# A change to a kernel

A Trainium2 kernel in raw Bass. Each change is traced through the code before it is run; then its result is given, and at the end why.

## The inputs

From the reference program:

~~~python
kernel_name = 'mk_gnn_preln_d4_gnn_r32_7e534f'
~~~

The reference program's inputs, by name, type and shape:

~~~text
x: float32 [3125, 128]
src: int32 [50000]
dst: int32 [50000]
edge_attr_32: float32 [50000, 32]
edge_attr_64: float32 [50000, 64]
edge_type_5: int32 [50000]
node_type_3: int32 [3125]
L0_gnn_We: float32 [3, 64, 128]
L0_gnn_be: float32 [3, 128]
L0_gnn_W1: float32 [3, 128, 128]
L0_gnn_b1: float32 [3, 128]
L0_gnn_W2: float32 [3, 128, 128]
L0_gnn_b2: float32 [3, 128]
L0_gnn_gamma: float32 [3, 128]
L0_gnn_beta: float32 [3, 128]
L1_gnn_WQ: float32 [5, 128, 128]
L1_gnn_WK: float32 [5, 128, 128]
L1_gnn_WV: float32 [5, 128, 128]
L1_gnn_a_vec: float32 [256]
L2_gnn_W_Q: float32 [3, 8, 16, 16]
L2_gnn_W_K: float32 [3, 8, 16, 16]
L2_gnn_W_V: float32 [3, 8, 16, 16]
L2_gnn_W_edge: float32 [5, 8, 16, 16]
L2_gnn_mu: float32 [8, 5]
L2_gnn_W_out: float32 [128, 128]
L2_gnn_b_out: float32 [128]
L2_gnn_ln1_g: float32 [128]
L2_gnn_ln1_b: float32 [128]
L2_gnn_W1: float32 [128, 512]
L2_gnn_b1: float32 [512]
L2_gnn_W2: float32 [512, 128]
L2_gnn_b2: float32 [128]
L2_gnn_ln2_g: float32 [128]
L2_gnn_ln2_b: float32 [128]
L3_gnn_W1: float32 [128, 288]
L3_gnn_b1: float32 [128]
L3_gnn_W2: float32 [128, 128]
L3_gnn_b2: float32 [128]
L3_gnn_Wu: float32 [128, 128]
L3_gnn_bu: float32 [128]
L3_gnn_gamma: float32 [128]
L3_gnn_beta: float32 [128]
~~~

## The kernel

This version passes the check below. Parts that the changes do not touch are left out, as marked.

~~~python
from contextlib import ExitStack
import numpy as np
import concourse.bass as bass
from concourse import mybir
F32 = mybir.dt.float32
I32 = mybir.dt.int32
BF16 = mybir.dt.bfloat16
U8 = mybir.dt.uint8
ALU = mybir.AluOpType
ACT = mybir.ActivationFunctionType
DVE, PE = mybir.EngineType.DVE, mybir.EngineType.PE
AX = mybir.AxisListType.X
P = 128
N, E, D = 3125, 50000, 128
NBLK = (N + P - 1) // P
NPAD = NBLK * P
LASTROWS = N - (NBLK - 1) * P
EA, EB = 64, 32
NREL, NTYPE, NHEAD = 5, 3, 8
HD = D // NHEAD
FF = 4 * D
EP, EC = 125, 400
B = 4
NT = -(-((E + NBLK * (P - 1)) // P) // (2 * B)) * 2 * B
NB = NT // B
REC = EA + EB + 4
SC = 8
# ... lines 28 to 34 stand in the diff
GT = NT // NG4
NCODE = NBLK * NREL
T1W = D + 4
EAB = EA + EB
W2N = D + NHEAD
LN_EPS = 1e-5
BIG = 1e30
def build(nc, a, out):
    ctx = ExitStack()
    with ctx:
        def sb(name, shape, dt=F32):
            return ctx.enter_context(nc.sbuf_tensor(name, shape, dt))
        def sem(name):
            return ctx.enter_context(nc.semaphore(name))
        def dram(name, shape, dt=F32):
            return nc.dram_tensor(name, shape, dt, kind="Internal").ap()
        rec = dram("slot_records", [NT * P + SPARE, REC])
        eat = dram("edge_attr_T", [NB, EAB, B * P])
# ... lines 53 to 58 stand in the diff
        ident = sb("ident", [P, P])
        iota_n = sb("iota_n", [P, P])
        ones = sb("ones", [P, P])
        tri = sb("tri", [P, P])
        dl = sb("dl", [P, NT])
        et = sb("et", [P, NT])
        idx1 = sb("idx1", [P, NT + B], I32)
        idx5 = sb("idx5", [P, NT + B], I32)
        nb = sb("nb", [P, NT], I32)
        score = sb("score", [P, NT * NHEAD])
        X = sb("X", [P, NBLK, D])
        HA = sb("HA", [P, NBLK * (D + W2N)])
        H, AG = HA[:, 0:NPAD].rearrange("p (b d) -> p b d", b=NBLK), HA[:, NPAD:NBLK * (D + W2N)]
        MX = sb("MX", [P, NBLK, NHEAD])
        last = sb("last", [P, NBLK], I32)
        iota_b = sb("iota_b", [P, P], BF16)
        dlb = sb("dlb", [P, NT], BF16)
        TY = sb("TY", [P, NT, NREL], BF16)
        KP = sb("KP", [P, 3, NCODE], BF16)
        QP = sb("QP", [P, NBLK, 3, NREL], BF16)
        MR = sb("MR", [P, NBLK, 2 * NREL])
        MRP = sb("MRP", [P, NBLK, 2, 3, NREL], BF16)
        arena = sb("arena", [P, 5 * NPAD])
        ring = sb("ring", [P, 4, B, T1W])
# ... lines 83 to 100 left out
        col = sb("col", [P, 16])
        b2row = sb("b2row", [1, D])
        ps = ctx.enter_context(nc.psum_tensor("ps", [P, 8, 512], F32))
        aren = arena[:, :]
        T = [aren[:, i * NPAD:(i + 1) * NPAD] for i in range(5)]
        slotr = sb("slotr", [P, 2, SC], I32)
        joined = sem("joined")
        dve_ch = sem("dve_chain")
        pn_full, pn_free = sem("node_psum_full"), sem("node_psum_free")
        ln_var, ln_std = sem("variance_ready"), sem("deviation_ready")
        w_in = sem("weights_in")
        t_out = sem("table_out")
        pool_go, pe_go = (sem(f"{e}_waits_passed") for e in ("pool", "pe"))
        rows_rdy, vals_rdy = sem("rel_rows_ready"), sem("key_rows_ready")
        rows_out = [sem(f"rel_rows_out{h}") for h in range(2)]
        keys_out = [sem(f"key_rows_out{h}") for h in range(2)]
        rows_ch = sem("records_chain")
        rank_sem, trs_sem = sem("places_chain"), sem("tr_score_chain")
        x_pad = sem("x_padding")
        bn_done = sem("feature_statistics")
        onehot_tr = sem("onehot_for_turning")
        relv_ps = sem("rel_vectors_in_psum")
        dve_made, pe_made, act_made = sem("dve_made"), sem("pe_made"), sem("act_made")
        (slot_fields, ends_set, kq_set, sc_set, seg_in, seg_set, gm_set, comb_in, mr_set, elu_in) = range(1, 11)
# ... lines 125 to 131 stand in the diff
        weight_set, vt_ps = sem("att_weight_set"), sem("value_rows_in_psum")
        nt_ps, nt_free = sem("node_terms_in_psum"), sem("node_terms_taken")
        STAGES = (["slots", "records"]
                  + [f"{n}{l}" for l in range(3) for n in ("weights", "gine", "sumT", "hiddenT", "outT", "out", "norm")]
                  + ["rel_weights", "rel_T", "rel_vectors", "rel_out"]
                  + ["tr_clear", "tr_weights", "tr_masked", "tr_T", "tr_keysT", "tr_qv", "tr_keys", "tr_values",
                     "trA", "tr_zero", "trB", "tr_mean", "tr_meanT", "tr_mixT", "tr_mix", "tr_norm1", "tr_norm1T",
                     "tr_hiddenT", "tr_ffT", "tr_ff", "tr_out"]
                  + ["mp_weights", "mp_T", "mp_node", "mp_table", "mp", "mp_sumT", "mp_msgT", "mp_updT", "mp_upd",
                     "mp_out"])
        class Join:
            def __init__(self, eng):
                self.eng, self.n = eng, 0
            def to(self, stage):
                upto = STAGES.index(stage) + 1
                assert upto > self.n, stage
                while self.n < upto:
                    self.n += 1
                    self.eng.drain()
                    self.eng.sem_inc(joined, 1)
                    self.eng.wait_ge(joined, 5 * self.n)
        class Chain:
            def __init__(self, eng, s):
                self.eng, self.s, self.n, self.base = eng, s, 0, 0
            def __call__(self, ins):
                self.n += 1
                ins.then_inc(self.s, 1)
                self.eng.wait_ge(self.s, self.base + self.n)
            def loop(self, start, stop, body, step=1):
# ... lines 161 to 164 left out
                with self.eng.Fori(start + step, stop, step) as i:
# ... lines 166 to 169 left out
        class Steps:
            def __init__(self, eng, s, per):
                self.eng, self.s, self.per, self.m = eng, s, per, per
            def start(self, n):
                assert self.m == self.per, (self.m, self.per)
                self.base, self.m = n * self.per, 0
            def step(self, ins):
                self.m += 1
                ins.then_inc(self.s, 1)
            def done(self):
                self.eng.wait_ge(self.s, self.base + self.m)
        class Batch:
            def __init__(self, r, s, of=0):
                self.r, self.s, self.of = r, s, of
                self.k = r * 4 + s
                self.n = r * 4 + (s + of * NB)
                self.h, self.s4 = s % 2, s % 4
                self.i = r * 2 + (s // 2 + of * (NB // 2))
                self.u = r + (s // 4 + of * (NB // 4))
            def back(self, lag):
                return Batch(self.r, self.s - lag, self.of)
            def has(self, lag):
                return not isinstance(self.k, int) or self.k >= lag
            def real(self):
# ... lines 194 to 202 stand in the diff
                while parts:
                    parts = [part for part in parts if next(part, "ended") != "ended"]
            for k in range(4 * lead):
                turn(k // 4, k % 4)
            with eng.Fori(lead, NB // 4) as r:
                for s in range(4):
                    turn(r, s)
            for k in range(NB, NB + deep):
                turn(k // 4, k % 4)
        def halves(eng, body, n):
            for i in range(2):
                for h in range(2):
                    body(i, h, 2 * i + h)
            with eng.Fori(2, n // 2) as i:
                for h in range(2):
                    body(i, h, i * 2 + h)
        def late(k, n):
            return not isinstance(k, int) or k >= n
        def blocks_of(eng, which, t):
            _, values = nc.values_load_multi_w_load_instructions(
                nb[0:1, bass.ds(t.k * B, B)], engines=[which], min_val=0, max_val=NBLK - 1,
                skip_runtime_bounds_check_because="nb counts the blocks that end at or before a tile, cut at NBLK - 1")
            return values
        class Sems:
            def __init__(self, p, *names, gath=False, ea=False):
                self.of = {n: sem(f"{p}_{n}") for n in names}
                self.gath = [sem(f"{p}_gathered{h}") for h in range(4)] if gath else None
                self.ea = [sem(f"{p}_attr_in{h}") for h in range(2)] if ea else None
            def __getitem__(self, name):
                return self.of[name]
        qg = Sems("gine", "edge", "onehot", "added", "relu", "sums", "acc", gath=True, ea=True)
        qm = Sems("max", "onehot", "turned", "onehotT", "node", "scores", "rows", "rows_sb", "scanned",
                  "back", "picked", "sums", "acc", "ch_scan", "ch_acc", gath=True)
        ql = Sems("look", "onehotT", "node", "picked", "q_copied")
        qs2 = Sems("seg", "onehot", "sums", "copied")
        qa = Sems("att", "onehotT", "node", "picked", "chain", "logits", "exp", "onehot", "sums", gath=True)
        qt = Sems("trB", "onehot", "turned", "onehotT", "node", "logits", "exp", "messages", "sums", "acc",
                  gath=True)
        qp = Sems("mp", "onehot", "turned", "onehotT", "node", "added", "relu", "sums", "acc", gath=True, ea=True)
        qs = Sems("sort", "chain", "keys", "spread", "perm", "moved", "attr_sb", "fields")
        fill_out, cst, cst2 = sem("records_filled"), sem("constants"), sem("index_constants")
        el_in = sem("edge_list_in")
        cnt_rdy, cnt_ps = sem("counts_ready"), sem("counts_in_psum")
        mask_set, moved_by = sem("block_masks_set"), sem("ranks_moved")
        att_in = [sem(f"attr_rows_in{h}") for h in range(2)]
        rec_rdy = sem("records_built")
        scat = [sem(f"records_scattered{h}") for h in range(2)]
        rin = [sem(f"records_in{h}") for h in range(4)]
        rout = [sem(f"attr_T_out{h}") for h in range(2)]
        fin = sem("result_out")
# ... lines 253 to 260 left out
        recb = T[2][:, 0:2 * SC * REC].rearrange("p (h c r) -> p h c r", h=2, c=SC)
        recin = T[3][:, 0:4 * B * REC].rearrange("p (h c r) -> p h c r", h=4, c=B)
        fillb = msg[:, :, :, :].rearrange("p a b d -> p (a b d)")[:, 0:FILL * REC].rearrange("p (s r) -> p s r", r=REC)
        keyT = T[4][:, 0:2 * B * P].rearrange("p (h b d) -> p h b d", h=2, b=B)
        perm = T[4][:, 2 * B * P:4 * B * P].rearrange("p (h b d) -> p h b d", h=2, b=B)
        eato = T[1][0:EAB, 0:2 * B * P].rearrange("p (h c) -> p h c", h=2)
        iota_p, iota_pi = pcol[:, 0:1], pcol[:, 1:2].bitcast(I32)
        cnt, prefix, tot, nt_f = (stat[:, q, 0:NBLK] for q in range(4))
        wend, wst, off = (small[:, 0, 0:NBLK], small[:, 1, 0:NBLK], small3[:, 0, 0:NBLK])
        nt_i = small2[:, 0, 0:NBLK].bitcast(I32)
        SK, PW = score[:, 0:NT], score[:, NT:2 * NT]
        XL = AG[:, 0:NPAD].rearrange("p (b d) -> p b d", b=NBLK)
        Qn = XL
        agg2 = AG[:, :].rearrange("p (b w) -> p b w", b=NBLK)
        agg3 = AG[:, 0:NBLK * (D + 1)].rearrange("p (b w) -> p b w", b=NBLK)
        S_, KE, CODE = (score[:, q * NT:(q + 1) * NT] for q in range(3))
        ENDE = score[:, 3 * NT:3 * NT + NT // 2].bitcast(BF16)
        NEK = score[0:GT, 1456:1456 + NG4 * (P + 1)].rearrange("p (g s) -> p g s", g=NG4)
        RST = score[0:GT, 1972:1972 + NG4 * P]
        RB = score[:, 2484:2484 + NT]
        row16 = T[1][0:GT, 0:512].bitcast(BF16).rearrange("p (w g s) -> p w g s", w=2, g=NG4)
        keyR = T[1][0:GT, 512:1024]
        relw = aren[:, NPAD:NPAD + 2 * NREL * D]
        vrow = aren[:, 4480:4480 + 2 * NREL * D].rearrange("p (h c) -> p h c", h=2)
# ... lines 285 to 291 stand in the diff
        FDP = aren[:, 11416:12664].bitcast(BF16).rearrange("p (i w t) -> p i w t", i=3, w=2)
        FDR = aren[:, 12664:12664 + 2 * NT].rearrange("p (w t) -> p w t", w=2)
        NM = aren[:, 9360:15600].rearrange("p (c t) -> p c t", t=NT)
        FD = aren[:, 0:2 * NREL * NT].rearrange("p (c t) -> p c t", t=NT)
        srow = oh[:, :, :, :].rearrange("p a b d -> p (a b d)").bitcast(BF16).rearrange("p (s w c) -> p s w c", s=4, w=2)
        ohb = oh[:, 0:2].rearrange("p a b d -> p (a b d)").bitcast(BF16).rearrange("p (s j d) -> p s j d", s=4, j=B)
        oT = ohT[:, :, :, :].rearrange("p a b d -> p (a b d)").bitcast(BF16).rearrange("p (h w c) -> p h w c", h=2, w=2)
        drow = ear[:, :, :].rearrange("p a c -> p (a c)").bitcast(BF16).rearrange("p (s c) -> p s c", s=4)
        junk = msg[:, 0:2].rearrange("p h j w -> p h j w")[:, :, :, 0:NCODE]
        psf = ps[:, :, :].rearrange("p b c -> p (b c)")
        relsum = psf[:, 0:NPAD].rearrange("p (b d) -> p b d", b=NBLK)
        T3 = [t.rearrange("p (b d) -> p b d", b=NBLK) for t in T]
        WK_o, WE = 768, score[:, 0:NREL * D]
        WQV = wt[:, 0:NTYPE * 2 * D].rearrange("p (t c) -> p t c", t=NTYPE)
        WKb = wt[:, WK_o:WK_o + NTYPE * D].rearrange("p (t c) -> p t c", t=NTYPE)
        WEb = WE.rearrange("p (t c) -> p t c", t=NREL)
        ntype_i = small2[:, 1, 0:NBLK].bitcast(I32)
        ntype_f = small3[:, 1, 0:NBLK]
        muv = small[:, 0, 0:NHEAD * NREL]
        ohx = T[0][:, 0:2 * B * P].rearrange("p (h b d) -> p h b d", h=2, b=B)
        kwb = T[0][:, 0:2 * NREL * D].rearrange("p (h c) -> p h c", h=2)
        def per_block(v):
            return v.unsqueeze(2).to_broadcast([P, NBLK, D])
        def per_feature(v):
            return v.unsqueeze(1).to_broadcast([P, NBLK, D])
        block = ctx.enter_context(nc.Block())
        @block.sync
        def _(sp):
# ... lines 320 to 350 left out
            def rows_in(i, h, k):
                if late(k, 2):
                    sp.wait_ge(scat[h], i * (16 * SC))
                sp.dma_start(recb[0:EP, h, :, 0:EA], e64[:, bass.ds(k * SC, SC), :]).then_inc(att_in[h], 16)
                sp.dma_start(recb[0:EP, h, :, EA:EA + EB], e32[:, bass.ds(k * SC, SC), :]).then_inc(att_in[h], 16)
# ... lines 356 to 360 left out
            for l in range(3):
# ... lines 362 to 373 left out
                def slots_in(t):
                    if t.late(4):
                        sp.wait_ge(qs["moved"], t.n - 3)
                    sp.dma_start(recin[:, t.s4], rt[:, bass.ds(t.k * B, B), :]).then_inc(rin[t.s4], 16)
                def attrs(t):
                    if t.late(2):
                        sp.wait_ge(qg["edge"], t.n - 1)
                    if l == 0:
                        sp.wait_ge(rout[t.h], t.i * 16 + 16)
                    sp.dma_start(ear[0:EA, t.h, :], eat[bass.ds(t.k, 1), 0:EA, :].rearrange("a p c -> p (a c)")).then_inc(qg.ea[t.h], 16)
                if l == 1:
                    sp.wait_ge(act_made, src_rows)
                    sp.dma_start(slotrow.rearrange("w (g p) s -> p w g s", g=NG4)[:, 0], row16[:, 0]).then_inc(rowsd_out, 16)
                    sp.dma_start(slotrow.rearrange("w (g p) s -> p w g s", g=NG4)[:, 1], row16[:, 1]).then_inc(rowsd_out, 16)
                run(sp, [(0, slots_in), (5, attrs)] if l == 0 else [(0, attrs)], l)
                if l == 1:
                    sp.wait_ge(rowsd_out, 32)
                join.to(f"norm{l}")
            for r in range(NREL):
                load(wt[:, r * D:(r + 1) * D], a["L1_gnn_WV"][r])
                load(relw[:, r * D:(r + 1) * D], a["WKT"][r])
                load(relw[:, (NREL + r) * D:(NREL + r + 1) * D], a["WQT"][r])
            column(0, a["L1_gnn_a_vec"][D:2 * D])
            column(1, a["L1_gnn_a_vec"][0:D])
            landed()
            join.to("rel_vectors")
            t1v = tab1.rearrange("(b p r) w -> b p (r w)", p=P, r=NREL)
            for b in range(NBLK):
                sp.wait_ge(rows_rdy, b + 1)
# ... lines 403 to 408 stand in the diff
                load(WQV[s, :, h * HD:(h + 1) * HD], a["L2_gnn_W_Q"][:, h].rearrange("t d f -> d t f"))
                load(WQV[s, :, D + h * HD:D + (h + 1) * HD], a["L2_gnn_W_V"][:, h].rearrange("t d f -> d t f"))
                load(WKb[s, :, s], a["L2_gnn_W_K"][:, h].rearrange("t d f -> d t f"))
                load(WEb[s, :, s], a["L2_gnn_W_edge"][:, h].rearrange("t d f -> d t f"))
            load(muv, a["L2_gnn_mu"].rearrange("h r -> (h r)").rearrange("(a c) -> a c", a=1).to_broadcast([P, NHEAD * NREL]))
            load(ntype_i[:, 0:NBLK - 1], a["node_type_3"][0:(NBLK - 1) * P].rearrange("(b p) -> p b", p=P),
                 allow_slow_non_contiguous=True)
            load(ntype_i[0:LASTROWS, NBLK - 1:NBLK], a["node_type_3"][(NBLK - 1) * P:N].rearrange("(p a) -> p a", a=1))
            landed()
            join.to("tr_qv")
            t2v = tab2k.rearrange("(b p r) w -> b p (r w)", p=P, r=NREL)
            for b in range(NBLK):
                sp.wait_ge(vals_rdy, 2 * (b + 1))
                sp.dma_start(t2v[b], kwb[:, b % 2, :]).then_inc(keys_out[b % 2], 16)
            sp.wait_ge(keys_out[0], 16 * 13)
            sp.wait_ge(keys_out[1], 16 * 12)
            table(tab2v, T3[4], 4)
            join.to("trB")
            load(wt[:, 0:D], a["L2_gnn_W_out"])
            load(wt[:, D:D + FF], a["L2_gnn_W1"])
            load(wt[:, D + FF:D + 2 * FF].rearrange("p (c n) -> p c n", c=4), a["L2_gnn_W2"].rearrange("(c p) n -> p c n", p=P))
            column(0, a["L2_gnn_b_out"])
            for c in range(4):
                column(1 + c, a["L2_gnn_b1"][c * P:(c + 1) * P])
# ... lines 433 to 455 left out
            def attrs3(t):
                if t.late(2):
                    sp.wait_ge(qp["node"], t.n - 1)
                sp.dma_start(ear[0:EB, t.h, :], eat[bass.ds(t.k, 1), EA:EAB, :].rearrange("a p c -> p (a c)")).then_inc(qp.ea[t.h], 16)
            run(sp, [(0, attrs3)])
# ... lines 461 to 466 left out
        def _(pool):
            join = Join(pool)
            pool.memset(ones[:, :], 1.0).then_inc(cst, 1)
            pool.iota(idx5[:, 0:NT], pattern=[[1, NT]], base=0, channel_multiplier=0).then_inc(cst, 1)
# ... lines 471 to 483 left out
            join.to("slots")
            def scatter(i, h, k):
                pool.wait_ge(rec_rdy, k + 1)
                pool.sem_inc(pool_go, 1)
                for c in range(SC):
                    pool.indirect_dma_start(
                        out=rec[:, :], out_offset=bass.IndirectOffsetOnAxis(ap=slotr[:, h, c:c + 1], axis=0),
                        in_=recb[:, h, c, :], in_offset=None).then_inc(scat[h], 16)
            halves(pool, scatter, EC // SC)
            def gathers(q, free, table, width, idx, of=0, first=False):
                for k in range(NB):
                    n = k + of * NB
                    if first:
                        pool.wait_ge(qs["fields"], 4 * k + 4)
                    if n >= 4:
                        pool.wait_ge(q[free], n - 3)
                    for j in range(B):
                        pool.indirect_dma_start(
                            out=ring[:, k % 4, j, 0:width], out_offset=None, in_=table[:, :],
                            in_offset=bass.IndirectOffsetOnAxis(ap=idx[:, k * B + j:k * B + j + 1], axis=0)).then_inc(q.gath[k % 4], 16)
            for l in range(3):
                join.to(f"weights{l}")
                gathers(qg, "added", tab0, D, idx1, l, l == 0)
            join.to("rel_vectors")
# ... lines 508 to 523 stand in the diff
            gathers(qt, "messages", tab2v, D, idx1)
            join.to("mp_table")
            gathers(qp, "added", tab3, D, idx1)
            join.to("mp_out")
        @block.vector
        def _(dve):
            join = Join(dve)
            ch = Chain(dve, dve_ch)
            V = nc.vector
            norms = [0]
            def tt(o, x, y, op):
                return V.tensor_tensor(o, x, y, op)
            def norm(src, dst, relu=False, gb=False):
                for _ in norm_parts(src, dst, relu, gb):
                    pass
            def norm_parts(src, dst, relu=False, gb=False):
                for b in range(NBLK):
                    V.bn_stats(lnst[:, b, :], src[:, b, :]).then_inc(bn_done, 1)
                dve.wait_ge(bn_done, NBLK * (norms[0] + 1))
                m0, v0, m1, v1 = (lnst[:, :, c] for c in (1, 2, 4, 5))
                mean, var, gap = (stat[:, q, 0:NBLK] for q in (0, 1, 2))
                yield
                ch(tt(mean, m0, m1, ALU.add))
                ch(tt(gap, m0, m1, ALU.subtract))
                ch(tt(var, v0, v1, ALU.add))
# ... lines 549 to 569 left out
            ch(V.tensor_copy(iota_t, idx5[:, 0:NT]))
            ch(V.tensor_copy(iota_n[:, :], idx5[:, 0:P]))
            ch(V.tensor_copy(iota_b[:, :], idx5[:, 0:P]))
# ... lines 573 to 579 left out
            ch(V.memset(idx5[:, :], 0))
# ... lines 581 to 617 left out
            def build_rows(i, h, k):
                dve.wait_ge(att_in[h], i * 32 + 32)
                if late(k, 2):
                    dve.wait_ge(scat[h], i * (16 * SC))
                V.tensor_scalar(slotr[0:EP, h, :], slot[:, bass.ds(k * SC, SC)], 0.0, None, ALU.add).then_inc(rows_ch, 1)
                V.tensor_scalar(recb[0:EP, h, :, EA + EB:REC], fields[:, bass.ds(k * SC, SC), :], 0.0, None,
# ... lines 624 to 649 left out
            def onehot(made, used, buf, t, count):
                depth = buf.shape[1]
                n = count(t)
                if late(n, depth):
                    dve.wait_ge(used, n - (depth - 1))
                if made is qg["onehot"] and t.of == 0:
                    dve.wait_ge(qs["fields"], t.n * 4 + 4)
                tt(buf[:, t.s4 % depth], iota_n[:, :].unsqueeze(1).to_broadcast([P, B, P]),
                   dl[:, bass.ds(t.k * B, B)].unsqueeze(2).to_broadcast([P, B, P]), ALU.is_equal).then_inc(made, 1)
# ... lines 659 to 664 left out
            def accumulate(q, t, dst, src, op=ALU.add):
                blocks = blocks_of(dve, DVE, t)
                for j in range(B):
                    if t.late(1) or j:
# ... lines 669 to 672 left out
            def into(agg, w):
                return lambda b: agg[:, bass.ds(b, 1), 0:w].rearrange("p a w -> p (a w)")
# ... lines 675 to 677 left out
            def sort_keys(t):
# ... lines 679 to 682 left out
                if t.late(4):
# ... lines 684 to 691 left out
            def sort_places(t):
# ... lines 693 to 700 left out
                if t.late(2):
# ... lines 702 to 704 left out
            def sort_fields(t):
                dve.wait_ge(qs["moved"], t.n + 1)
                f = ps[:, 5, t.h * 64:t.h * 64 + 4 * B].rearrange("p (j c) -> p j c", j=B)
                for dst, c in ((idx1, 0), (dl, 1), (et, 2), (idx5, 3)):
                    V.tensor_scalar(dst[:, bass.ds(t.k * B, B)], f[:, :, c], 0.0, None, ALU.add).then_inc(qs["fields"], 1)
            def acc_gine(t):
                dve.wait_ge(qg["sums"], t.n + 1)
                yield from accumulate(qg, t, into(XL, D), lambda j: ps[:, 2 + t.h, j * P:(j + 1) * P])
            def add_gine(t):
                dve.wait_ge(qg.gath[t.s4], t.u * (16 * B) + 16 * B)
                dve.wait_ge(qg["edge"], t.n + 1)
                if t.late(2):
                    dve.wait_ge(qg["relu"], t.n - 1)
                tt(mraw[:, t.h], ps[:, t.h, :].rearrange("p (j d) -> p j d", j=B), ring[:, t.s4, :, 0:D], ALU.add).then_inc(qg["added"], 1)
# ... lines 719 to 733 left out
            for l in range(3):
# ... lines 735 to 737 left out
                one = onehots(qg["onehot"], qg["sums"], oh)
                if l == 0:
                    run(dve, [(3, sort_fields), (0, sort_keys), (10, acc_gine), (7, add_gine), (1, sort_places), (7, one)], l)
                else:
                    run(dve, [(3, acc_gine), (0, one), (1, add_gine)], l)
                dve.wait_ge(qg["acc"], NB * B * (l + 1))
# ... lines 744 to 772 left out
            def lookup_onehots(t):
                dve.wait_ge(srin[t.s4], t.u * 16 + 16)
                if t.late(2):
                    dve.wait_ge(ql["node"], t.n - 1)
                V.tensor_scalar(oT[:, t.h], srow[:, t.s4], iota_p, None, ALU.is_equal).then_inc(ql["onehotT"], 1)
            def pick_k(t):
                dve.wait_ge(ql["node"], t.n + 1)
                if t.late(1):
                    dve.wait_ge(ql["picked"], t.n * B)
                for j in range(B):
                    V.scalar_tensor_tensor(junk[:, t.h, j, :], iota_n[:, 0:NCODE], CODE[:, bass.ds(t.k * B + j, 1)],
                                           ps[:, 5 + t.h, j * NCODE:(j + 1) * NCODE], ALU.is_equal, ALU.mult,
                                           accum_out=KE[:, bass.ds(t.k * B + j, 1)]).then_inc(ql["picked"], 1)
            run(dve, [(3, pick_k), (1, lookup_onehots)])
            dve.wait_ge(ql["picked"], NB * B)
            dve.wait_ge(ql["q_copied"], NB)
# ... lines 789 to 817 left out
            def segment_onehots(t):
                if t.late(4):
                    dve.wait_ge(qs2["sums"], t.n - 3)
                tt(ohb[:, t.s4], iota_b[:, :].unsqueeze(1).to_broadcast([P, B, P]),
                   dlb[:, bass.ds(t.k * B, B)].unsqueeze(2).to_broadcast([P, B, P]), ALU.is_equal).then_inc(qs2["onehot"], 1)
            def segment_parts(t):
                dve.wait_ge(qs2["sums"], t.n + 1)
                V.reduce_sum(NM[:, :, bass.ds(t.k * B, B)].rearrange("p c j -> p j c"),
                             ps[:, 3 + t.h, 0:B * 9 * NREL].rearrange("p (j i c) -> p j c i", j=B, i=3), AX).then_inc(qs2["copied"], 1)
            run(dve, [(2, segment_parts), (0, segment_onehots)])
            dve.wait_ge(qs2["copied"], NB)
# ... lines 829 to 844 left out
            for b0 in range(0, NBLK, 5):
# ... lines 846 to 848 left out
                for i in range(5):
                    ch(V.tensor_copy(MR[:, b0 + i, :], FD[:, :, bass.ds(at[i], 1)].rearrange("p c a -> p (c a)")))
# ... lines 851 to 855 left out
            def dst_onehots(t):
                dve.wait_ge(drin[t.s4], t.u * 16 + 16)
                if t.late(2):
                    dve.wait_ge(qa["node"], t.n - 1)
                V.tensor_scalar(oT[:, t.h, 0], drow[:, t.s4], iota_p, None, ALU.is_equal).then_inc(qa["onehotT"], 1)
            ch_w = Steps(dve, qa["chain"], 4)
            def logits(t):
                ch_w.start(t.n)
                dve.wait_ge(qa["node"], t.n + 1)
                got = ps[:, 7, 0:B * 6 * NREL].rearrange("p (j c r) -> p j c r", j=B, c=6)
                pick = mraw[:, t.h].rearrange("p j d -> p (j d)")[:, 0:B * 6 * NREL]
                own = TY[:, bass.ds(t.k * B, B), :].unsqueeze(2).to_broadcast([P, B, 6, NREL])
# ... lines 868 to 871 left out
                dve.sem_inc(qa["picked"], 1)
# ... lines 873 to 876 left out
                ch_w.step(tt(x, S_[:, bass.ds(t.k * B, B)], m, ALU.subtract))
# ... lines 878 to 882 left out
                dve.sem_inc(qa["logits"], 1)
            def weighted_onehots(t):
                dve.wait_ge(qa["exp"], t.n + 1)
# ... lines 886 to 889 left out
                if t.late(4):
                    dve.wait_ge(qa["sums"], t.n - 3)
                for j in range(B):
                    ins = V.tensor_scalar(oh[:, t.s4, j, :], iota_n[:, :], dl[:, bass.ds(t.k * B + j, 1)], w[:, j:j + 1],
                                          ALU.is_equal, ALU.mult)
                ins.then_inc(qa["onehot"], 1)
            run(dve, [(5, weighted_onehots), (3, logits), (1, dst_onehots)])
# ... lines 897 to 907 left out
            def scan_max(n):
                def body(t):
# ... lines 910 to 914 left out
                    if t.late(2):
# ... lines 916 to 930 left out
            def acc_max(n):
                def body(t):
                    ch_acc.start(t.n)
                    dve.wait_ge(qm["sums"], t.n + 1)
# ... lines 935 to 946 left out
            def acc_pair(q, agg, w):
                def body(t):
                    dve.wait_ge(q["sums"], t.n + 1)
# ... lines 950 to 976 left out
            def tr_score(t):
                ch_tr.start(t.k)
                s = small3[:, t.s4, 0:B * NHEAD]
                if t.late(4):
                    dve.wait_ge(qm["rows"], t.n - 3)
                ch_tr.step(V.tensor_scalar(small3[:, t.s4, 32:64].rearrange("p (j g) -> p j g", j=B),
                                      dl[:, bass.ds(t.k * B, B)].unsqueeze(2).to_broadcast([P, B, NHEAD]), 0.0, None, ALU.add))
                yield
                ch_tr.done()
                dve.wait_ge(qm.gath[t.s4], t.u * (16 * B) + 16 * B)
                dve.wait_ge(qm["node"], t.k + 1)
                ch_tr.step(tt(mraw[:, t.h], ps[:, 2 + t.h, :].rearrange("p (j d) -> p j d", j=B), ring[:, t.s4, :, 0:D], ALU.mult))
# ... lines 989 to 994 left out
                ch_tr.step(V.tensor_scalar(score[:, bass.ds(t.k * (B * NHEAD), B * NHEAD)], s, 0.0, None, ALU.add))
                yield
                ch_tr.done()
            run(dve, [(11, acc_max(NHEAD)), (4, tr_score), (7, scan_max(NHEAD)), (7, onehots(qm["onehot"], qm["sums"], oh)),
                      (0, onehots(onehot_tr, qm["turned"], ohx, lambda t: t.k))])
            dve.wait_ge(qm["acc"], NB * B)
# ... lines 1001 to 1003 left out
            def tr_logit(t):
                dve.wait_ge(qt["node"], t.n + 1)
                if t.late(4):
                    dve.wait_ge(qt["exp"], t.n - 3)
                tt(small3[:, t.s4, 0:B * NHEAD], score[:, bass.ds(t.k * (B * NHEAD), B * NHEAD)],
                   ps[:, 2 + t.h, 0:B * NHEAD], ALU.subtract).then_inc(qt["logits"], 1)
            def tr_message(t):
                dve.wait_ge(qt["exp"], t.n + 1)
                dve.wait_ge(qt.gath[t.s4], t.u * (16 * B) + 16 * B)
                for j in range(B):
                    ins = tt(msg[:, t.s4, j, 0:D].rearrange("p (g d) -> p g d", g=NHEAD),
                             ring[:, t.s4, j, 0:D].rearrange("p (g d) -> p g d", g=NHEAD),
                             msg[:, t.s4, j, D:W2N].unsqueeze(2).to_broadcast([P, NHEAD, HD]), ALU.mult)
                ins.then_inc(qt["messages"], 1)
            run(dve, [(5, acc_pair(qt, agg2, W2N)), (3, tr_message), (2, tr_logit), (0, onehots(qt["onehot"], qt["sums"], oh))])
            dve.wait_ge(qt["acc"], NB * B)
# ... lines 1020 to 1049 left out
            def mp_add(t):
                dve.wait_ge(qp.gath[t.s4], t.u * (16 * B) + 16 * B)
                dve.wait_ge(qp["node"], t.n + 1)
                if t.late(2):
                    dve.wait_ge(qp["relu"], t.n - 1)
                tt(mraw[:, t.h], ps[:, 2 + t.h, :].rearrange("p (j d) -> p j d", j=B), ring[:, t.s4, :, 0:D], ALU.add).then_inc(qp["added"], 1)
            run(dve, [(4, acc_pair(qp, agg3, D + 1)), (2, mp_add), (0, onehots(qp["onehot"], qp["sums"], oh))])
            dve.wait_ge(qp["acc"], NB * B)
# ... lines 1058 to 1063 left out
        def _(act):
# ... lines 1065 to 1091 left out
            def relu(q):
                def body(t):
                    act.wait_ge(q["added"], t.n + 1)
                    if t.late(4):
                        act.wait_ge(q["sums"], t.n - 3)
                    A.activation(msg[:, t.s4, :, 0:D], mraw[:, t.h], ACT.Relu).then_inc(q["relu"], 1)
                return body
            def attrs_out(t):
                act.wait_ge(qs["moved"], t.n + 1)
                if t.late(2):
# ... lines 1102 to 1104 left out
                act.dma_start(eat[bass.ds(t.k, 1), :, :].rearrange("a p c -> p (a c)"), eato[:, t.h, :]).then_inc(rout[t.h], 16)
# ... lines 1106 to 1112 left out
            for l in range(3):
# ... lines 1114 to 1116 left out
                if l == 0:
                    run(act, [(3, attrs_out), (8, relu(qg))], l)
                    for h in range(2):
                        act.wait_ge(rout[h], 16 * (NB // 2))
                else:
                    run(act, [(2, relu(qg))], l)
# ... lines 1123 to 1140 left out
                act.wait_ge(vt_ps, b + 1)
                s = 2 * (b % 2)
                A.activation(vrow[:, b % 2, 0:512], ps[:, s, :], ACT.Copy)
                A.activation(vrow[:, b % 2, 512:NREL * D], ps[:, s + 1, 0:D], ACT.Copy).then_inc(rows_rdy, 1)
            def lookup_rows_in(t):
                if t.late(4):
                    act.wait_ge(ql["onehotT"], t.n - 3)
                act.dma_start(srow[:, t.s4], slotrow[:, bass.ds(t.k * B, B), :].rearrange("w t s -> w (t s)").unsqueeze(0)
                              .to_broadcast([P, 2, B * P])).then_inc(srin[t.s4], 16)
            def q_copied(t):
                act.wait_ge(ql["node"], t.n + 1)
                A.activation(QE[:, bass.ds(t.k * B, B), :, :].rearrange("p j i r -> p j (i r)"),
                             ps[:, 4 + 3 * t.h, 0:B * 3 * NREL].rearrange("p (j c) -> p j c", j=B), ACT.Copy).then_inc(ql["q_copied"], 1)
            run(act, [(0, lookup_rows_in), (3, q_copied)])
            act.wait_ge(dve_made, seg_in)
            A.activation(XR, XR, ACT.Exp).then_inc(act_made, 1)
            act.wait_ge(dve_made, comb_in)
            A.activation(NM[:, 0:NREL, :], NM[:, 0:NREL, :], ACT.Exp)
            A.activation(NM[:, 2 * NREL:3 * NREL, :], NM[:, 2 * NREL:3 * NREL, :], ACT.Exp).then_inc(act_made, 1)
            def att_in(t):
                if t.late(4):
                    act.wait_ge(qa["onehotT"], t.n - 3)
                act.dma_start(drow[:, t.s4], slotrow[1:2, bass.ds(t.k * B, B), :].rearrange("w t s -> w (t s)")
                              .to_broadcast([P, B * P])).then_inc(drin[t.s4], 16)
# ... lines 1165 to 1171 stand in the diff
            def onehotT(q, count):
                def body(t):
                    n = count(t)
                    act.wait_ge(q["turned"], n + 1)
                    if t.has(2):
                        act.wait_ge(q["node"], n - 1)
                    A.activation(ohT[:, t.h], ps[:, t.h, :].rearrange("p (j d) -> p j d", j=B), ACT.Copy).then_inc(q["onehotT"], 1)
                return body
            def score_rows(n):
                def body(t):
                    act.wait_ge(qm["rows"], t.n + 1)
                    if t.late(2):
                        act.wait_ge(qm["scanned"], t.n - 1)
                    A.activation(tz[0:B * n, t.h, :], ps[0:B * n, 4 + t.h, 0:2 * P], ACT.Copy).then_inc(qm["rows_sb"], 1)
                return body
            join.to("rel_out")
            join.to("tr_masked")
            turned(T[0])
            turned(T[1])
            turned(T[2])
            join.to("tr_T")
            product(T[3], ACT.Copy, 0.0)
            join.to("tr_keysT")
            for b in range(NBLK):
# ... lines 1196 to 1202 left out
            def picked(t):
                act.wait_ge(qm["back"], t.n + 1)
                if t.late(4):
                    act.wait_ge(qm["sums"], t.n - 3)
# ... lines 1207 to 1210 left out
            run(act, [(6, score_rows(NHEAD)), (9, picked), (2, onehotT(qm, lambda t: t.k))])
            join.to("tr_zero")
            def tr_exp(t):
                act.wait_ge(qt["logits"], t.n + 1)
                if t.late(4):
                    act.wait_ge(qt["sums"], t.n - 3)
                A.activation(msg[:, t.s4, :, D:W2N], small3[:, t.s4, 0:B * NHEAD].rearrange("p (j g) -> p j g", j=B), ACT.Exp).then_inc(qt["exp"], 1)
            run(act, [(2, tr_exp), (0, onehotT(qt, lambda t: t.n))])
# ... lines 1219 to 1244 left out
            run(act, [(2, relu(qp)), (0, onehotT(qp, lambda t: t.n))])
# ... lines 1246 to 1263 left out
        def _(pe):
# ... lines 1265 to 1294 left out
            def sums(q, w, out_of, ready="relu", rhs=None, taken=None):
                def body(t):
                    pe.wait_ge(q["onehot"], t.n + 1)
                    pe.wait_ge(q[ready], t.n + 1)
                    if taken:
                        if t.late(1):
                            pe.wait_ge(q[taken], t.n * 2)
                    elif t.late(2):
# ... lines 1303 to 1306 left out
                    ins.then_inc(q["sums"], 1)
                return body
            def edge_terms(t):
                pe.wait_ge(qg.ea[t.h], t.i * 16 + 16)
                if t.late(2):
# ... lines 1312 to 1316 left out
            def keys_spread(t):
                pe.wait_ge(qs["keys"], t.n + 1)
                if t.late(2):
# ... lines 1320 to 1323 left out
            def moved(t):
                pe.wait_ge(qs["perm"], t.n + 1)
                if t.late(1):
# ... lines 1327 to 1334 left out
            seg_gine = sums(qg, D, lambda t, j: ps[:, 2 + t.h, j * P:(j + 1) * P])
# ... lines 1336 to 1345 left out
            for l in range(3):
# ... lines 1347 to 1349 left out
                if l == 0:
                    run(pe, [(9, seg_gine), (6, edge_terms), (2, moved), (0, keys_spread)], l)
                else:
                    run(pe, [(2, seg_gine), (0, edge_terms)], l)
# ... lines 1354 to 1381 left out
            def lookups(t):
                pe.wait_ge(ql["onehotT"], t.n + 1)
                if t.late(2):
# ... lines 1385 to 1387 left out
                for j in range(B):
# ... lines 1389 to 1391 left out
                    ins = M.matmul(ps[:, 4 + 3 * t.h, j * 3 * NREL:(j + 1) * 3 * NREL], by_dst,
                                   QP[:, bass.ds(blocks[j], 1), :, :].rearrange("p a i r -> p (a i r)"), start=True, stop=True)
                ins.then_inc(ql["node"], 1)
            run(pe, [(2, lookups)])
# ... lines 1396 to 1404 left out
            pe.wait_ge(dve_made, gm_set)
            def segment_sums(t):
                pe.wait_ge(qs2["onehot"], t.n + 1)
                if t.late(2):
                    pe.wait_ge(qs2["copied"], t.n - 1)
                for j in range(B):
                    o = 9 * NREL * j
                    ins = M.matmul(ps[:, 3 + t.h, o:o + 9 * NREL], ohb[:, t.s4, j, :],
                                   GM[:, bass.ds(t.k * B + j, 1), :, :].rearrange("p a i c -> p (a i c)"), start=True, stop=True)
                ins.then_inc(qs2["sums"], 1)
            run(pe, [(1, segment_sums)])
            pe.wait_ge(qs2["copied"], NB)
            for z in range(7):
                n = min(512, NPAD - z * 512)
                M.matmul(ps[:, z, 0:n], b2row[0:1, :], wt[0:1, 0:n], start=True, stop=False)
            pe.wait_ge(dve_made, mr_set)
            def att_lookups(t):
                pe.wait_ge(qa["onehotT"], t.n + 1)
                if t.late(1):
                    pe.wait_ge(qa["picked"], t.n)
                blocks = blocks_of(pe, PE, t)
                for j in range(B):
                    ins = M.matmul(ps[:, 7, j * 6 * NREL:(j + 1) * 6 * NREL], oT[:, t.h, 0, j * P:(j + 1) * P],
                                   MRP[:, bass.ds(blocks[j], 1), :, :, :].rearrange("p a c i r -> p (a c i r)"), start=True, stop=True)
# ... lines 1429 to 1445 stand in the diff
            ins.then_inc(pe_made, 1)
            join.to("rel_out")
            def turn_onehot(q, count, made="onehot", buf=oh):
                def body(t):
                    pe.wait_ge(q[made] if made else onehot_tr, count(t) + 1)
                    if t.has(2):
                        pe.wait_ge(q["onehotT"], count(t) - 1)
                    for j in range(B):
                        ins = M.transpose(ps[:, t.h, j * P:(j + 1) * P], buf[:, t.s4 % buf.shape[1], j, :], ident[:, :])
                    ins.then_inc(q["turned"], 1)
                return body
            def turn_scores(n):
                def body(t):
                    pe.wait_ge(qm["scores"], t.n + 1)
                    if t.late(2):
                        pe.wait_ge(qm["rows_sb"], t.n - 1)
                    M.transpose(ps[0:B * n, 4 + t.h, 0:P], small3[:, t.s4, 0:B * n], ident[:, :])
                    M.transpose(ps[0:B * n, 4 + t.h, P:2 * P], small3[:, t.s4, 32:32 + B * n], ident[:, :]).then_inc(qm["rows"], 1)
                return body
            def turn_maxima(n):
                def body(t):
                    pe.wait_ge(qm["scanned"], t.n + 1)
                    if t.late(1):
                        pe.wait_ge(qm["picked"], t.n)
# ... lines 1470 to 1484 left out
            def rows_at(v, w):
                return lambda b: v[:, bass.ds(b, 1), 0:w].rearrange("p a w -> p (a w)")
# ... lines 1487 to 1510 left out
            run(pe, [(10, sums(qm, 0, lambda t, j: ps[:, 7, t.h * 64 + 9 * j:t.h * 64 + 9 * j + 9], ready="picked", taken="ch_acc",
# ... lines 1512 to 1515 left out
            run(pe, [(4, sums(qt, W2N, pair(W2N), ready="messages")),
# ... lines 1517 to 1550 left out
            def nd_mp(t):
                pe.wait_ge(qp["onehotT"], t.n + 1)
                pe.wait_ge(qp.ea[t.h], t.i * 16 + 16)
                if t.late(2):
# ... lines 1555 to 1561 left out
            run(pe, [(3, sums(qp, D + 1, pair(D + 1))), (1, nd_mp), (0, turn_onehot(qp, own))])
# ... lines 1563 to 1580 left out
def kernel(**inputs):
# ... lines 1582 to 1586 left out
    laid.update({name: np.transpose(inputs[of], axes) for name, (of, axes) in _TURNED.items()})
# ... lines 1588 to 1595 left out
~~~

## The check

Each version is built for the chip and then run in the instruction-level simulator with its race detector on. The run must end, and the outputs must be finite and agree with the reference within bounds. A version can fail by a data race, a semaphore race, a deadlock, NaN or inf, wrong values, a read of memory that it has not written, or a refusal by the build. The simulator fills memory that was never written with NaN and refuses most reads of bytes that still belong to an earlier tile.

## Change 1, to the kernel above

~~~diff
--- before.py
+++ after.py
@@ -28,7 +28,7 @@
 FILL = 13
 SPARE = 2 * SC * P
 HEAD = 16
-PRE = 12
+DEEP = 12
 G = 400
 NG = NPAD // G
 NG4 = 4
@@ -53,6 +53,7 @@
         tab0 = dram("table_gine", [NPAD, D])
         tab1 = dram("table_rel", [NPAD * NREL, D])
         slotrow = dram("slot_rows", [2, NT, P], BF16)
+        vals = dram("slot_values", [NB, P, B * D])
         tab2k = dram("table_keys", [NPAD * NREL, D])
         tab2v = dram("table_values", [NPAD, D])
         tab3 = dram("table_msg", [NPAD, D])
@@ -125,7 +126,8 @@
         (rows_turned, ends_turned, kq_ps, sc_turned, seg_back, rel_sums) = range(1, 7)
         (dst_rows, src_rows, key_rows, ends_copied, seg_exp, comb_exp, elu_exp) = range(1, 8)
         rowsd_out = sem("slot_rows_out")
-        first_values = sem("first_values_in")
+        values_in = [sem(f"slot_values_in{h}") for h in range(4)]
+        values_out = [sem(f"slot_values_out{h}") for h in range(4)]
         drin = [sem(f"dst_rows_in{h}") for h in range(4)]
         srin = [sem(f"lookup_rows_in{h}") for h in range(4)]
         kw_ps = sem("key_rows_in_psum")
@@ -194,9 +196,9 @@
                 return not isinstance(self.k, int) or 0 <= self.k < NB
             def late(self, lag):
                 return not isinstance(self.n, int) or self.n >= lag
-        def run(eng, stages, of=0, lead=0):
+        def run(eng, stages, of=0):
             deep = max(lag for lag, _ in stages)
-            lead = max(lead, -(-deep // 4) + 1)
+            lead = -(-deep // 4) + 1
             def turn(r, s):
                 parts = [body(t) for lag, body in stages for t in [Batch(r, s, of).back(lag)] if t.real()]
                 parts = [part for part in parts if part is not None]
@@ -285,7 +287,7 @@
         GM = aren[:, 0:9360].bitcast(BF16).rearrange("p (t i c) -> p t i c", t=NT, i=3)
         QE = aren[:, 9360:15600].rearrange("p (t i r) -> p t i r", t=NT, i=3)
         rest = aren[:, 15600:15600 + 2 * NCODE]
-        vpre = HA[:, 0:PRE * B * D].rearrange("p (k j d) -> p k j d", k=PRE, j=B)
+        vdeep = HA[:, 0:DEEP * B * D].rearrange("p (k j d) -> p k j d", k=DEEP, j=B)
         FR = aren[0:GT, 9360:9360 + 513]
         XR = aren[0:GT, 9880:9880 + 1024].rearrange("p (w s) -> p w s", w=2)
         DR = aren[0:GT, 10904:10904 + 512]
@@ -403,6 +405,9 @@
                 sp.dma_start(t1v[b], vrow[:, b % 2, :]).then_inc(rows_out[b % 2], 16)
             sp.wait_ge(rows_out[0], 16 * 13)
             sp.wait_ge(rows_out[1], 16 * 12)
+            for k in range(NB):
+                sp.wait_ge(qa.gath[k % 4], 16 * B * (k // 4 + 1))
+                sp.dma_start(vals[k], vdeep[:, k % DEEP].rearrange("p j d -> p (j d)")).then_inc(values_out[k % 4], 16)
             join.to("tr_clear")
             for h in range(NHEAD):
                 s = slice(h * HD, (h + 1) * HD)
@@ -508,16 +513,14 @@
             pool.wait_ge(rows_out[0], 16 * 13)
             pool.wait_ge(rows_out[1], 16 * 12)
             for k in range(NB):
-                if k >= PRE + 4:
-                    pool.wait_ge(qa["sums"], k - 3)
+                if k >= 4:
+                    pool.wait_ge(qa.gath[k % 4], 16 * B * (k // 4))
+                if k >= DEEP:
+                    pool.wait_ge(values_out[k % 4], 16 * ((k - DEEP) // 4 + 1))
                 for j in range(B):
-                    row = bass.IndirectOffsetOnAxis(ap=idx5[:, k * B + j:k * B + j + 1], axis=0)
-                    if k < PRE:
-                        pool.indirect_dma_start(out=vpre[:, k, j, :], out_offset=None, in_=tab1[:, :],
-                                                in_offset=row).then_inc(first_values, 16)
-                    else:
-                        pool.indirect_dma_start(out=ring[:, k % 4, j, 0:D], out_offset=None, in_=tab1[:, :],
-                                                in_offset=row).then_inc(qa.gath[k % 4], 16)
+                    pool.indirect_dma_start(
+                        out=vdeep[:, k % DEEP, j, :], out_offset=None, in_=tab1[:, :],
+                        in_offset=bass.IndirectOffsetOnAxis(ap=idx5[:, k * B + j:k * B + j + 1], axis=0)).then_inc(qa.gath[k % 4], 16)
             join.to("tr_values")
             gathers(qm, "scores", tab2k, D, idx5)
             join.to("tr_zero")
@@ -1165,7 +1168,12 @@
             def att_exp(t):
                 act.wait_ge(qa["logits"], t.n + 1)
                 A.activation(small4[:, t.s4, B:2 * B], small4[:, t.s4, 0:B], ACT.Exp).then_inc(qa["exp"], 1)
-            run(act, [(4, att_exp), (0, att_in)])
+            def values_back(t):
+                act.wait_ge(values_out[t.s4], t.u * 16 + 16)
+                if t.late(4):
+                    act.wait_ge(qa["sums"], t.n - 3)
+                act.dma_start(ring[:, t.s4, :, 0:D], vals[bass.ds(t.k, 1)].rearrange("a p (j d) -> p (a j) d", j=B)).then_inc(values_in[t.s4], 16)
+            run(act, [(4, att_exp), (0, att_in), (2, values_back)])
             act.wait_ge(dve_made, elu_in)
             A.activation(T3[0], T3[0], ACT.Exp).then_inc(act_made, 1)
             root()
@@ -1429,17 +1437,13 @@
                 ins.then_inc(qa["node"], 1)
             def att_sums(t):
                 pe.wait_ge(qa["onehot"], t.n + 1)
-                early = isinstance(t.k, int) and t.k < PRE
-                if early:
-                    pe.wait_ge(first_values, 16 * B * PRE)
-                else:
-                    pe.wait_ge(qa.gath[t.s4], t.u * (16 * B) + (16 * B - 16 * B * (PRE // 4)))
+                pe.wait_ge(values_in[t.s4], t.u * 16 + 16)
                 blocks = blocks_of(pe, PE, t)
                 for j in range(B):
                     ins = M.matmul(psf[:, bass.ds(blocks[j] * D, D)], oh[:, t.s4, j, :],
-                                   vpre[:, t.k, j, :] if early else ring[:, t.s4, j, 0:D], start=False, stop=False)
+                                   ring[:, t.s4, j, 0:D], start=False, stop=False)
                 ins.then_inc(qa["sums"], 1)
-            run(pe, [(6, att_sums), (2, att_lookups)], lead=PRE // 4 + 2)
+            run(pe, [(6, att_sums), (2, att_lookups)])
             for z in range(7):
                 n = min(512, NPAD - z * 512)
                 ins = M.matmul(ps[:, z, 0:n], b2row[0:1, :], wt[0:1, 0:n], start=False, stop=True)
~~~

### Trace

1. Hunks in order.
 - `PRE` becomes `DEEP = 12`.
 - A DRAM buffer `vals` [NB, P, 512] is added.
 - `first_values` goes; `values_in[4]` and `values_out[4]` arrive.
 - `run` loses its `lead` argument.
 - `vpre` becomes `vdeep`, the same HA columns.
 - SP gains a loop storing `vdeep` slots to `vals`.
 - Pool gathers every batch into `vdeep[:, k % DEEP]`, with new waits.
 - Act gains `values_back`, loading `vals` into `ring`.
 - PE's `att_sums` waits `values_in` and always reads `ring`.

2. Numbers. NBLK = 25 and NPAD = 3200. (50000 + 3175) // 128 = 415, rounded up to a multiple of 8: NT = 416. NB = 104, so each semaphore of four serves 26 batches. `vdeep` takes 12·4·128 = 6144 of HA's 25·264 = 6600 columns. It fits, exactly as `vpre` did, and no SBUF is added.

3. Names and shapes. No printed line still uses `PRE`, `vpre` or `first_values`. The store source `vdeep[:, k % DEEP]` flattens to [128, 512], which matches `vals[k]`. The load views `vals` as `"a p (j d) -> p (a j) d"`, [128, 4, 128], which matches `ring[:, t.s4, :, 0:D]`. The grouping of `a` across `p` has the same form as the `"a p c -> p (a c)"` loads of `eat`. SP and Act issue plain F32 copies with no cast, so the hardware queues may carry them.

4. Pool's gather waits. For k = 0..3 there is none beyond `rows_out`. For k = 4 it waits `qa.gath[0]` ≥ 64, so batch 0 has landed before batch 4 increments that semaphore. For k = 8 it waits ≥ 128, and for k = 103 `gath[3]` ≥ 64·25 = 1600. Only one batch of four DMAs is therefore outstanding per `gath` semaphore. SP's wait of 64·(k // 4 + 1) can be met only by all four gathers of batch k plus its predecessors. These counts are exact.

5. Slot reuse in `vdeep`. At k = 12 Pool waits `values_out[0]` ≥ 16·(0 // 4 + 1) = 16, meant to say that store 0 has read slot 0. At k = 16 it is `values_out[0]` ≥ 32, for store 4. At k = 103 it is `values_out[3]` ≥ 16·(91 // 4 + 1) = 368, for store 91, the 23rd of its class. The arithmetic names the right store, since 12 is a multiple of 4. Whether the value can be reached by other stores depends on which stores can be outstanding together.

6. Which stores share `values_out[0]` in flight? SP's body is
 `sp.wait_ge(qa.gath[k % 4], 16 * B * (k // 4 + 1))` then `sp.dma_start(vals[k], ...).then_inc(values_out[k % 4], 16)`.
 SP never waits for `values_out`. Store 4 starts after gather 4 lands. Gather 4 was issued after `gath[0]` ≥ 64, which says nothing of store 0. Gather 8 waits `gath[0]` ≥ 128, which again says nothing of stores 0 or 4. The first `values_out` wait on this path is Pool's at k = 12. So stores 0, 4 and 8 can all be in flight on `values_out[0]`.

7. Could the queue order them? All stores leave SP in program order. The Trainium skill's DMA page states that completion is not FIFO per issuing engine, that a copy runs on up to 16 engines each posting its own +1, and that two DMAs in flight sharing one semaphore let a wait pass before the earlier one has fully landed. It asks for one semaphore per in-flight slot. Here there are up to three stores per semaphore, so store 4's early +1s can make up store 0's missing ones. Queue order does not close it.

8. Does any consumer order them indirectly? `values_back(0)` on Act waits `values_out[0]` ≥ 16, but nothing flows from Act back to SP or to gathers 4 and 8. In the middle, at k = 48, gather 48 waits for store 36's count (160), so stores 40 and 44 may be outstanding when store 48 starts. The window of three persists for the rest of the loop.

9. Consequence. Act's wait for 16 at batch 0 can be met partly by store 4 or 8, after which the load reads `vals[0]` bytes that may not have landed. Pool's wait at k = 12 can likewise pass while store 0 still reads slot 0. In both places unordered increments can meet one wait. The printed double-buffered stores differ: `slots_in` waits `qs["moved"]` before reusing `rin[t.s4]`, and `attrs` waits `qg["edge"]` before reusing `qg.ea[t.h]`.

10. `values_in`. Load 4 waits `qa["sums"]` ≥ 1 (t.n = 4), and PE's sum 0 waited `values_in[0]` ≥ 16. Load 4 thus starts after load 0 has landed, and also after PE has read ring slot 0. For k = 103, `qa["sums"]` ≥ 100 covers batch 99. PE waits 16·(25 + 1) = 416. This pair is sound.

11. Is there a deadlock on Act? Turn T issues `att_exp(T-4)`, `att_in(T)`, `values_back(T-2)`. The last waits for the sum of batch T-6, whose exp was issued two turns earlier and whose values were loaded in turn T-4. SP's loop depends only on Pool, and Pool only on SP's stores, with 12 slots of slack. No cycle appears.

12. Removing `lead` on PE: deep = 6 gives lead = ceil(6 / 4) + 1 = 3. The old value 5 was needed only for the static `early` branch, now gone. `t.u` for lagged batches is r + (s // 4), correct for negative s.

13. HA lifetime: gathers now write HA until batch 103, where formerly HA was read until batch 11. SP's stores must finish before the values come back, and `elu_in` is waited for after Act's run in program order. Other HA users in this stretch stand in left-out lines and are not guessed at.

14. Ranking. Counts, shapes and the `ring` handshake hold. The fault is `values_out`, with up to three unordered stores per semaphore and waits on intermediate values by both Pool and Act. It is met at the first of those waits, as a semaphore race; the stale read of `vals` follows from it. The remaining chance of passing lies in the checker treating one queue's DMAs as completing in order. The forecast is that the race detector will reject a `values_out` wait.

Verdict before the run: it fails with a semaphore race (chance of passing: 22 in 100).

### Result

The version failed with a semaphore race.

~~~text
SemaphoreRace: Pool (I-5658) waits for semaphore $131 slot_values_out0 >= 16, which can be met by SP (I-602) (incremented it to 16) and also by SP (I-618) (incremented it to 48): on hardware the wait may pass after either.
~~~

## Trying a fix

Steps 6 and 9 found this. The Pool wait for slot_values_out0 >= 16 is the k = 12 one, meant for store 0 (I-602, to 16); I-618, to 48, is the class's third store, store 8. Each store needs its predecessor's count before SP issues it.

~~~diff
--- before.py
+++ after.py
@@ -408,4 +408,6 @@
             for k in range(NB):
                 sp.wait_ge(qa.gath[k % 4], 16 * B * (k // 4 + 1))
+                if k >= 4:
+                    sp.wait_ge(values_out[k % 4], 16 * (k // 4))
                 sp.dma_start(vals[k], vdeep[:, k % DEEP].rearrange("p j d -> p (j d)")).then_inc(values_out[k % 4], 16)
             join.to("tr_clear")
~~~

Store k now starts only after store k - 4 has landed, so every increment beyond a count that Pool or Act waits for is ordered after the counted ones. SP waits only for its own earlier stores, which closes no cycle; the last count is 400 at k = 103. No buffer grows. The risk left is a second fault in the longer use of HA or in a left-out line. Chance of passing: 87 in 100.

The patched version passed the check.

The pass bears out that the shared `values_out` increments were the one fault the check saw; the patched version was not run on a chip. The added wait cures it. It gives up overlap among stores of one class, while the four classes may still overlap. Pool could instead wait, before gather k, for store k - 4, at the cost of most of the twelve slots' slack.

## Why change 1 failed

The Trainium skill's DMA page decides it: completion is not FIFO per issuing engine, and of two DMAs in flight on one semaphore the later can fill the earlier one's count. Before the change, `first_values` was awaited only at its full total, and each `ring` gather after the first four (batches 12 to 15, one batch per `gath` semaphore) waited for `qa["sums"]`.

A chip would be exposed too (not run): Pool could overwrite a slot still being stored, and Act could load `vals` rows not yet written.

The trace in hindsight. The forecast was right. Steps 6 and 7 decided it: they counted three stores on one semaphore and applied the completion rule. Step 5's wait at k = 12 is the reported one. One detail is false: step 9 calls `slots_in` and `attrs` double-buffered stores, but both issue loads into SBUF, and `rin` rotates over four slots; the waits that it quotes are as printed, and the verdict does not rest on the word. Step 9's other exposed wait, Act's for batch 0, belongs to the same fault and is ordered by the same added line; the message names only Pool's. The patched version keeps the `ring` handshake of step 10, the Act order of step 11 and the shapes of step 3, and the check raised nothing there. Step 13 left the other HA users to unprinted lines; the pass shows no conflict in simulation and settles nothing about a chip.

To carry over. When a change adds DMAs that share a rotating set of semaphores, count how many can be in flight on one semaphore before anything waits for it; a wait for an intermediate value is safe only if every increment that it does not count is ordered after the wait itself, or after the increments that it counts, as when the next DMA on that semaphore is issued after the earlier one has completed.
